# A change to a kernel

A Trainium2 kernel in raw Bass. Each change is traced through the code before it is run; then its result is given, and at the end why.

## The inputs

From the reference program:

~~~python
kernel_name = 'mk_gps_d1_gnn_r8_8db45e'
~~~

The reference program's inputs, by name, type and shape:

~~~text
x: float32 [6250, 512]
src: int32 [100000]
dst: int32 [100000]
L0_gnn_W: float32 [512, 512]
L0_gnn_a_src: float32 [512]
L0_gnn_a_dst: float32 [512]
L0_gnn_bias: float32 [512]
L0_mix_Wqkv: float32 [1536, 512]
L0_mix_temperature: float32 [8, 1, 1]
L0_mix_Wproj: float32 [512, 512]
L0_mix_bproj: float32 [512]
L0_ffn_router_w: float32 [512, 8]
L0_ffn_w1: float32 [8, 512, 256]
L0_ffn_b1: float32 [8, 256]
L0_ffn_w2: float32 [8, 256, 512]
L0_ffn_b2: float32 [8, 512]
L0_ffn_gamma: float32 [8, 512]
L0_ffn_beta: float32 [8, 512]
~~~

## The kernel

This version passes the check below. Parts that the changes do not touch are left out, as marked.

~~~python
from contextlib import ExitStack
import numpy as np
import concourse.bass as bass
from concourse import mybir
F32 = mybir.dt.float32
BF16 = mybir.dt.bfloat16
I32 = mybir.dt.int32
U32 = mybir.dt.uint32
ALU = mybir.AluOpType
ACT = mybir.ActivationFunctionType
AX = mybir.AxisListType
ds = bass.ds
P = 128
N, D, E = 6250, 512, 100000
NT = -(-N // P)
NP = NT * P
CH = 512
TPC = CH // P
VT = 6
HT = VT // 2
VE = VT * P
EP = 136 * VE
ET = EP // P
NC = EP // CH
assert EP >= E + VE and EP % CH == 0
KC = D // P
HD = P // 2
NH = 2 * KC
NE, F = 8, 256
# ... lines 30 to 39 left out
AT_BITS = 10
# ... lines 41 to 69 left out
def tiles(eng, n=NT, r=2):
    assert n % r == 1
    with eng.Fori(0, n // r) as i:
        for s in range(r):
            yield r * i + s, s, i
    yield n - 1, 0, n // r
# ... lines 76 to 80 left out
def lagged(eng, n, depth, last=1, r=2):
    at = lambda tau: tuple((tau - k, (tau - k) % r, (tau - k) // r) if 0 <= tau - k < n else None for k in range(depth + 1))
    lo = depth + (n - last - depth) % r
    for tau in range(lo):
        yield at(tau)
    with eng.Fori(0, (n - last - lo) // r) as i:
        for q in range(r):
            yield tuple((r * i + (lo + q - k), (lo + q - k) % r, i + (lo + q - k) // r) for k in range(depth + 1))
    for tau in range(n - last, n + depth):
        yield at(tau)
class Steps:
    def __init__(self, eng, sem, k):
        self.eng, self.sem, self.k, self.base, self.n = eng, sem, k, 0, 0
# ... lines 94 to 96 left out
    def done(self, ins):
        self.n += 1
        ins.then_inc(self.sem, 1)
    def settle(self):
        self.eng.wait_ge(self.sem, self.base + self.n)
def gps_layer(nc, a, out):
    _, at = const_layout()
    dram = lambda name, shape, dt=F32: nc.dram_tensor(name, shape, dt).ap()
    h_rows = dram("h_rows", [NP, D])
    src_lo = dram("src_lo", [EP], BF16)
# ... lines 107 to 112 stand in the diff
        def sem(name):
            return whole.enter_context(nc.semaphore(name))
        def sb(scope, name, shape, dt=F32):
            return scope.enter_context(nc.sbuf_tensor(name, shape, dt))
        def psum(scope, name, shape=(P, D), dt=F32):
            return scope.enter_context(nc.psum_tensor(name, list(shape), dt))
        held = {}
        def hold(eng, s, value):
            name = str(eng.engine)
            if name not in held:
                held[name] = sem(f"held_{len(held)}")
            eng.wait_ge(s, value)
            eng.sem_inc(held[name], 1)
        cst = sb(whole, "cst", list(a["consts"].shape))
        C = {n: cst[:, lo:hi] for n, (lo, hi) in at.items()}
        router = sb(whole, "router", [P, KC, NE])
        logits = sb(whole, "logits", [P, NT, NE])
        graph = whole.enter_context(ExitStack())
        qT = sb(graph, "qT", [P, KC, NP])
        src_col = sb(graph, "src_col", [P, ET], I32)
        dst_col = sb(graph, "dst_col", [P, ET])
        es_col = sb(graph, "es_col", [P, ET])
        es2_col = sb(graph, "es2_col", [P, ET])
        k_head = sb(graph, "k_head", [P, KC, NH])
        fold_w = sb(graph, "fold_w", [P, KC, D])
        ranges = sb(graph, "ranges", [1, NT * 2], I32)
        w_self = sb(graph, "w_self", [P, NT])
        with ExitStack() as sc:
            wqkv = sb(sc, "wqkv", [P, KC, 3 * D])
            temp = sb(sc, "temp", [P, KC])
# ... lines 143 to 149 stand in the diff
            wg = sb(pj, "wg", [P, KC, D])
            ps = ExitStack()
            w_nat = sb(ps, "w_nat", [P, KC, D])
            avec = sb(ps, "avec", [P, KC, 2])
            dst_i = sb(ps, "dst_i", [P, ET], I32)
            lin_i = sb(ps, "lin_i", [ROWP, EP // ROWP], I32)
            lin_lo = sb(ps, "lin_lo", [ROWP, EP // ROWP], BF16)
            lohi_sb = sb(ps, "lohi_sb", [ROWP, 2, RT])
# ... lines 158 to 161 left out
            loaded = sem("setup_loaded")
            ints = sem("setup_ints")
            saved = sem("setup_saved")
            r_loaded = sem("range_loaded")
            tri = sem("range_offsets")
            with ps:
                u_ps = psum(ps, "u_ps")
                off_ps = psum(ps, "off_ps")
                u_done = sem("u_done")
                with nc.Block() as block:
# ... lines 172 to 192 left out
                    def _(pe):
                        pe.wait_ge(loaded, 144)
                        for k in range(KC):
                            for j in range(KC):
                                last = nc.tensor.matmul(u_ps[:, 2 * k:2 * k + 2], w_nat[:, j, k * P:(k + 1) * P],
                                                        avec[:, j, :], start=(j == 0), stop=(j == KC - 1))
                        last.then_inc(u_done, 1)
                        pe.wait_ge(ints, 19)
                        nc.tensor.matmul(off_ps[0:NT, 0:1], C["before"][0:NT, 0:NT], rout[:, 1:2],
                                         start=True, stop=True).then_inc(tri, 1)
                    @block.vector
                    def _(dve):
# ... lines 205 to 251 left out
                        step.done(nc.vector.scalar_tensor_tensor(rout[:, 0:1], rout[:, 1:2], float(1 << AT_BITS), rout[:, 0:1],
                                                                 ALU.mult, ALU.add))
# ... lines 254 to 259 left out
            with pj:
                XR = 4
                hT = [sb(pj, f"hxnT{s}", [P, KC, P]) for s in (0, 1)]
                front_sems = []
                def psem(name):
                    front_sems.append(pj.enter_context(nc.semaphore(name)))
                    return front_sems[-1]
                with ExitStack() as nm:
                    xb = [sb(nm, f"xb{s}", [P, D]) for s in range(XR)]
# ... lines 269 to 300 stand in the diff
                                    nc.vector.bn_aggr(mv[s][:], bn[s][:]).then_inc(mv_ready, 1)
                                if back:
                                    t, s, i = back
# ... lines 304 to 314 stand in the diff
                            for now, back in lagged(pe, NT, 1, 1, XR):
                                if now:
                                    t, s, i = now
                                    pe.wait_ge(xn_ready, t + 1 + XR)
                                    pe.wait_ge(xnT_ready, t + 1)
                                    for c in range(KC):
                                        last = nc.tensor.transpose(T_ps[s][:, c * P:(c + 1) * P], xn[s][:, c * P:(c + 1) * P], C["ident"])
                                    last.then_inc(T_done, 1)
                                if back:
                                    t, s, i = back
                                    pe.wait_ge(xnT_ready, t + 1 + XR)
                                    pe.wait_ge(e_kept, t + 1)
                                    for c in range(KC):
                                        last = nc.tensor.matmul(e_ps[s][:, 0:2], hT[s % 2][:, c, :], u[:, c, :], start=(c == 0), stop=(c == KC - 1))
                                    last.then_inc(e_done, 1)
                        @block.scalar
                        def _(act):
                            act.sem_inc(xnT_ready, XR)
                            act.sem_inc(e_done, 2)
                            for now, back in lagged(act, NT, 1, 1, XR):
                                if now:
                                    t, s, i = now
                                    act.wait_ge(T_done, t + 1 + XR)
                                    act.wait_ge(xnT_kept, t - 1) if not isinstance(t, int) or t > 1 else None
                                    act.wait_ge(e_done, t + 1)
                                    nc.scalar.copy(hT[s % 2][:].rearrange("p c k -> p (c k)"), T_ps[s][:]).then_inc(xnT_ready, 1)
                                    hold(act, xnT_ready, t + 1 + XR)
                                    nc.scalar.copy(qT[:, :, ds(t * P, P)], hT[s % 2][:]).then_inc(xnT_kept, 1)
                                if back:
# ... lines 344 to 346 left out
                                    nc.scalar.copy(ed_n[:, ds(t, 1)], e_ps[s][:, 1:2]).then_inc(e_kept, 1)
                            act.wait_ge(e_kept, NT + XR)
                            act.wait_ge(xnT_kept, NT)
# ... lines 350 to 358 left out
                lo_in = [sem(f"lo_in{s}") for s in range(4)]
                h_out = [sem(f"h_out{s}") for s in (0, 1)]
                g_in = sem("g_in")
                low_step, fetched, h_done, hb_ready, split = (psem("k_" + n) for n in ("low_step", "fetched", "h_done", "hb_ready", "split"))
                apart, hot_ready, rows_done, rows_free, mask_ready, cols_ready = (psem("k_" + n) for n in (
                    "apart", "hot_ready", "rows_done", "rows_free", "mask_ready", "cols_ready"))
                hot_odd = psem("k_hot_odd")
                with nc.Block() as block:
# ... lines 367 to 393 left out
                    def _(pool):
                        pool.wait_ge(low_step, 2)
                        nc.gpsimd.partition_all_reduce(lows[:, 0:1], lows[:, 1:2], P, bass.bass_isa.ReduceOp.max).then_inc(low_step, 1)
                        for j, s, i, has_node in rounds(pool):
                            if not isinstance(j, int) or j > 0:
                                pool.wait_ge(rows_done, 2 * j - 1 + 2)
                            hold(pool, lo_in[2 * s], 16 * i + 16)
                            nc.gpsimd.tensor_scalar(hot[0][:], lo_row[2 * s][:], C["iota_col"], None, ALU.is_equal).then_inc(hot_ready, 1)
                    @block.scalar
                    def _(act):
                        def fetch(t, s):
                            hold(act, h_done, t + 1)
                            nc.scalar.copy(hT[s][:], qT[:, :, ds(t * P, P)]).then_inc(fetched, 1)
                        act.sem_inc(h_done, 2)
                        fetch(0, 0)
                        for j, s, i, has_node in rounds(act):
                            act.wait_ge(rows_done, 2 * j + 2)
                            act.wait_ge(lo_in[2 * s + 1], 16 * i + 16)
                            nc.scalar.activation(hot[1][:], lo_row[2 * s + 1][:], ACT.Abs, bias=C["minus_col"]).then_inc(apart, 1)
                            if not isinstance(j, int) or j < NT - 1:
                                fetch(j + 1, 1 - s)
                            act.wait_ge(apart, j + 1)
                            nc.scalar.activation(hot[1][:], hot[1][:], ACT.Relu, bias=C["ones"], scale=-1.0).then_inc(hot_odd, 1)
# ... lines 417 to 438 left out
                    def _(dve):
# ... lines 440 to 453 left out
                        nc.vector.tensor_scalar(lows[:, 1:2], lows[:, 0:1], -1.0, None, ALU.mult).then_inc(low_step, 1)
                        dve.wait_ge(g_in, 16)
                        def masks(c, b):
                            cols = hi_col[:, ds(c * LT, LT)].unsqueeze(2).broadcast_to([P, LT, NT])
                            hold(dve, cols_ready, c + 1)
                            nc.vector.tensor_tensor(mask[b][:], cols, C["iota_row"][:, 0:NT].unsqueeze(1).broadcast_to([P, LT, NT]),
                                                    ALU.is_equal).then_inc(mask_ready, 1)
                        def picks(c, b):
                            dve.wait_ge(mask_ready, c + 1)
                            dve.wait_ge(rows_done, c + 3)
                            nc.vector.tensor_tensor(prod[b][:], mask[b][:], row_ps[b][:, 0:LT * NT].rearrange("p (j n) -> p j n", n=NT), ALU.mult).then_inc(rows_free, 1)
# ... lines 465 to 481 left out
                        nc.vector.tensor_scalar(hi_col[:], es_col[:], lows[:, 0:1], None, ALU.add).then_inc(low_step, 1)
                        dve.wait_ge(low_step, 4)
                with nc.Block() as block:
                    @block.gpsimd
                    def _(pool):
                        for one in front_sems:
                            pool.sem_clear(one)
            def load_ranges(eng, t, n):
                _, found = nc.values_load_multi_w_load_instructions(ranges[:, ds(2 * t, n + 1)], [eng.engine], min_val=0, max_val=max(ET // VT + 1 << AT_BITS, NT * ET),
                                                                    skip_runtime_bounds_check_because="each part is asserted below")
                out, visits_to = [], nc.s_assert_within(eng.snap(found[1] & 0xFFFF), 0, NT * (ET // VT))
                for k in range(n):
                    first = nc.s_assert_within(eng.snap(found[2 * k] & ((1 << AT_BITS) - 1)), 0, ET - 2 * VT)
                    count = nc.s_assert_within(eng.snap(found[2 * k] >> AT_BITS), 2, ET // VT)
                    out.append((first, visits_to, nc.s_assert_within(eng.snap((visits_to + count) & 0xFFFF), 2, NT * (ET // VT))))
                    visits_to = out[-1][2]
                return out
            def visit_ranges(eng):
                second = []
                def of(t):
                    if second:
                        return second.pop()
                    both = load_ranges(eng, t, 1 if isinstance(t, int) else 2)
                    second.extend(both[1:])
                    return both[0]
                return of
# ... lines 508 to 518 stand in the diff
                peak, above = sb(pk, "peak", [P, NT]), sb(pk, "above", [P, NT])
                tmp = sb(pk, "tmp", [P, 2, NT])
                pq = sb(pk, "pq", [P, 2, NT])
# ... lines 522 to 540 stand in the diff
                    def _(sp):
                        sp.dma_start(pbias[:], a["pbias"].partition_broadcast(P)).then_inc(pb_in, 16)
                        for s in (0, 1):
                            sp.sem_inc(rest_out[s], 16)
                        for now, back in lagged(sp, NT, 1):
                            if now:
# ... lines 547 to 580 stand in the diff
                        dve.sem_inc(topped, 2)
                        nc.vector.tensor_scalar(above[:], es_n[:], lows[:, 0:1], None, ALU.add).then_inc(fin, 1)
                        def low_half(h):
                            return slice(h * HT, (h + 1) * HT)
                        for t, s, i in tiles(dve):
                            first, start, stop = range_of(t)
                            if not isinstance(t, int) or t > 0:
# ... lines 588 to 596 stand in the diff
                                    for j in range(h * HT, h * HT + HT):
                                        put = nc.vector.tensor_scalar(masked[:, j, :], window[:], dst_col[:, ds(at_tile + j, 1)], hi_col[:, ds(at_tile + j, 1)],
                                                                       ALU.is_equal, ALU.mult)
# ... lines 600 to 608 stand in the diff
                            nc.vector.tensor_tensor(by_node[:, ds(t, 1), :], folded[:, 0:1, :], folded[:, 2:3, :], ALU.max).then_inc(fold_step, 1)
                        for g in range(0, NT, 4):
                            n = min(4, NT - g)
                            dve.wait_ge(turned, g // 4 + 1)
                            nc.vector.tensor_reduce(peak[:, g:g + n], turn_ps[g // 4 % 2][:, 0:n * P].rearrange("p (t e) -> p t e", e=P), AX.X, ALU.max).then_inc(peaked, 1)
                        steps = Steps(dve, fin, 0)
                        steps.n = 1
                        def step(ins):
                            steps.done(ins)
                            steps.settle()
                        dve.wait_ge(peaked, -(-NT // 4))
                        es, ed = es_n[:], ed_n[:]
                        dve.wait_ge(fin, 1)
                        step(nc.vector.tensor_tensor(peak[:], peak[:], above[:], ALU.max))
                        step(nc.vector.scalar_tensor_tensor(tmp[:, 0, :], peak[:], lows[:, 0:1], ed, ALU.subtract, ALU.add))
                        step(nc.vector.scalar_tensor_tensor(peak[:], tmp[:, 0, :], 0.2, tmp[:, 0, :], ALU.mult, ALU.max))
                        step(nc.vector.tensor_tensor(pq[:, 0, :], ed, peak[:], ALU.subtract))
                        step(nc.vector.scalar_tensor_tensor(pq[:, 1, :], ed, 0.2, peak[:], ALU.mult, ALU.subtract))
                        step(nc.vector.tensor_tensor(tmp[:, 0, :], es, pq[:, 0, :], ALU.add))
                        step(nc.vector.scalar_tensor_tensor(tmp[:, 1, :], es, 0.2, pq[:, 1, :], ALU.mult, ALU.add))
                        step(nc.vector.tensor_tensor(tmp[:, 0, :], tmp[:, 0, :], tmp[:, 1, :], ALU.max))
                        nc.vector.tensor_copy(tmp[:, 1, :], tmp[:, 0, :]).then_inc(pq_ready, 1)
                        dve.wait_ge(pq_done, 1)
                    @block.scalar
# ... lines 633 to 691 stand in the diff
                                pe.wait_ge(peaked, g // 4 - 1)
# ... lines 693 to 730 stand in the diff
            e_pos = sb(ag, "e_pos", [P, 2, HT, P])
            e_neg = sb(ag, "e_neg", [P, 2, HT, P])
            e_top = sb(ag, "e_top", [P, 2, HT, P])
            W = sb(ag, "W", [P, VT, P])
            w_sum = sb(ag, "w_sum", [P, VT, P])
            w_total = sb(ag, "w_total", [P, P])
            window = sb(ag, "window", [P, P])
            pqb = [sb(ag, f"pqb{s}", [P, 2, P]) for s in (0, 1)]
            capped = sb(ag, "capped", [NH, P])
            den = sb(ag, "den", [P, NH])
            wide = [sb(ag, f"wide{s}", [P, D]) for s in (0, 1)]
            qd = [sb(ag, f"qd{s}", [P, KC, P]) for s in (0, 1)]
            own, xr, mixed, part, x2, xf = ([sb(ag, f"a_{n}{s}", [P, D]) for s in (0, 1)] for n in ("own", "xr", "mixed", "part", "x2", "xf"))
            o, below, eo, xfT = (sb(ag, f"a_{n}", [P, D]) for n in ("o", "below", "eo", "xfT"))
            rs, sd, mv = ([sb(ag, f"a_{n}{s}", [P, 2]) for s in (0, 1)] for n in ("rs", "sd", "mv"))
# ... lines 746 to 749 left out
            row_in = [sem(f"row_in{j}") for j in range(VT)]
            pq_in, own_in, x2_out, xf_out = ([sem(f"{n}{s}") for s in (0, 1)] for n in ("pq_in", "own_in", "x2_out", "xf_out"))
            window_ready, router_in, landed, idx_ready = (sem("a_" + n) for n in ("window_ready", "router_in", "landed", "idx_ready"))
            e_ready, top_ready, w_ready, row_used, summed, half_summed, total_ready = (sem("a_" + n) for n in (
                "e_ready", "top_ready", "w_ready", "row_used", "summed", "half_summed", "total_ready"))
            den_done, cap_ready, turned, inv_ready, wide_ready, spread_done, qd_ready, y_done, s_done = (sem("a_" + n) for n in (
                "den_done", "cap_ready", "turned", "inv_ready", "wide_ready", "spread_done", "qd_ready", "y_done", "s_done"))
            rs_step, mixed_ready, part_ready, o_ready, elu_step, x2_step, x2_ready = (sem("a_" + n) for n in (
                "rs_step", "mixed_ready", "part_ready", "o_ready", "elu_step", "x2_step", "x2_ready"))
            bn_ready, mv_ready, var_ready, rstd_ready, nm_ready, xf_ready, T_done, xfT_ready, l_done, l_copied = (sem("a_" + n) for n in (
                "bn_ready", "mv_ready", "var_ready", "rstd_ready", "nm_ready", "xf_ready", "T_done", "xfT_ready", "l_done", "l_copied"))
            with nc.Block() as block:
                @block.sync
                def _(sp):
# ... lines 764 to 770 left out
                    for now, back, _, _, back4, _, back6 in lagged(sp, NT, 6):
# ... lines 772 to 781 left out
                        if back6:
                            t, s, i = back6
                            sp.wait_ge(xf_ready, t + 3)
                            sp.dma_start(xf_rows[ds(t * P, P), 0:D], xf[s][:]).then_inc(xf_out[s], 16)
                        if now:
                            t, s, i = now
                            first, start, stop = range_of(t)
# ... lines 789 to 800 left out
                def _(pool):
                    range_of = visit_ranges(pool)
                    for now, _, _, back3 in lagged(pool, NT, 3):
                        if now:
                            t, s, i = now
                            first, start, stop = range_of(t)
# ... lines 807 to 820 left out
                def _(act):
# ... lines 822 to 829 left out
                    for now, _, back2, _, back4, back5, back6 in lagged(act, NT, 6, 3):
                        if now:
                            t, s, i = now
                            hold(act, pq_in[s], 32 * i + 32)
                            first, start, stop = range_of(t)
# ... lines 835 to 878 left out
                def _(pe):
# ... lines 880 to 902 left out
                        nc.tensor.matmul(s_ps[:, 0:1], w_total[:], C["ones"], start=True, stop=True).then_inc(s_done, 1)
                    def visit(v, s, opens):
                        for j in range(VT):
                            pe.wait_ge(w_ready, VT * v + j + 1)
                            pe.wait_ge(row_in[j], 16 * v + 16)
                            nc.tensor.matmul(acc_ps[s][:], W[:, j, :], G[j][:], start=(opens and j == 0), stop=(j == VT - 1),
                                             skip_group_check=True).then_inc(row_used, 1)
# ... lines 910 to 914 left out
                    for now, back, _, _, back4, back5 in lagged(pe, NT, 5, 4):
                        if now:
                            t, s, i = now
                            first, start, stop = range_of(t)
# ... lines 919 to 954 left out
                def _(dve):
# ... lines 956 to 1013 left out
                    for now, back, back2, back3 in lagged(dve, NT, 3, 3):
                        if now:
                            t, s, i = now
                            first, start, stop = range_of(t)
# ... lines 1018 to 1079 left out
        with ExitStack() as ex:
# ... lines 1081 to 1087 left out
            PK = 8
# ... lines 1089 to 1092 left out
            with ExitStack() as ro:
                top, first, dif = sb(ro, "top_logit", [P, 2, NT]), sb(ro, "first", [P, NT]), sb(ro, "dif", [P, 2, NT])
                rest, spare = sb(ro, "rest", [P, NT, NE]), sb(ro, "spare", [P, NT, NE])
# ... lines 1096 to 1117 left out
                    sem("r_" + n) for n in ("step", "dif_ready", "exp_ready", "picks_ready", "picks_counted", "lo_ready", "hi_ready", "row_named",
                                            "tile_named", "hot_used"))
                with nc.Block() as block:
                    @block.sync
                    def _(sp):
                        sp.wait_ge(nobody_ready, 1)
                        for b in (NP, NP + P):
                            sp.dma_start(xf_rows[b:b + P, :], nobody[:]).then_inc(kept, 16)
                            sp.dma_start(out[b:b + P, :], nobody[:, 0:D]).then_inc(kept, 16)
                        sp.wait_ge(weight_ready, 1)
                        sp.dma_start(xf_rows[0:NP, D:D + NE].rearrange("(t p) e -> p t e", p=P), weight[:]).then_inc(kept, 16)
                        sp.wait_ge(kept, 80)
                    @block.gpsimd
                    def _(pool):
                        nc.gpsimd.memset(nobody[:], 0.0).then_inc(nobody_ready, 1)
                        for dst, src in ((w1[:], a["w1"]), (w2[:], a["w2"]), (b1[:], a["b1"]), (b2[:], a["b2"].partition_broadcast(P)),
                                         (gamma[:], a["gamma"].partition_broadcast(P)), (beta[:], a["beta"].partition_broadcast(P))):
                            nc.gpsimd.dma_start(dst, src).then_inc(weights_in, 16)
                        for c in range(NT // QT):
                            b = c % 2
                            pool.wait_ge(hi_ready, c + 1)
                            if c >= 2:
                                pool.wait_ge(hot_used, c - 1)
                            for k in (0, 1):
                                last = nc.gpsimd.tensor_scalar(named[b][:, k, :, 0, :], hot_hi[b][:, k], C["row_no"], None, ALU.mult)
                            last.then_inc(row_named, 1)
                    @block.scalar
                    def _(act):
                        act.wait_ge(dif_ready, 1)
                        nc.scalar.activation(dif[:, 1, :], dif[:, 0, :], ACT.Exp).then_inc(exp_ready, 1)
                        for c in range(NT // QT):
                            b = c % 2
                            act.wait_ge(hi_ready, c + 1)
                            if c >= 2:
                                act.wait_ge(hot_used, c - 1)
                            for j in range(QT):
                                last = nc.scalar.activation(named[b][:, :, j, 1, :], hot_hi[b][:, :, j, :], ACT.Copy, scale=float(c * QT + j))
                            last.then_inc(tile_named, 1)
                    @block.tensor
                    def _(pe):
                        flat = lambda v: v.rearrange("p t e -> p (t e)")
                        pe.wait_ge(picks_ready, 1)
                        nc.tensor.matmul(ahead_ps[:, 0:NT * NE], C["before"], flat(picked_by[:]), start=True, stop=True)
                        nc.tensor.matmul(count_ps[:, 0:NT * NE], C["ones_row"], flat(picked_by[:]), start=True, stop=True).then_inc(picks_counted, 1)
                        for c in range(NT // QT):
                            b = c % 2
                            pe.wait_ge(lo_ready, c + 1)
                            pe.wait_ge(row_named, c + 1)
                            pe.wait_ge(tile_named, c + 1)
                            for k in (0, 1):
                                for j in range(QT):
                                    last = nc.tensor.matmul(token_ps[:, 0:2 * ST], hot_lo[b][:, k, j, :], named[b][:, k, j].rearrange("p o s -> p (o s)"),
                                                            start=(c + k + j == 0), stop=(c == NT // QT - 1 and k == 1 and j == QT - 1))
                            last.then_inc(hot_used, 1)
                    @block.vector
                    def _(dve):
# ... lines 1174 to 1234 left out
                        for c in range(NT // QT):
# ... lines 1236 to 1240 left out
                            for hot, of, w, ready in ((hot_hi, hi, ST, hi_ready), (hot_lo, lo, P, lo_ready)):
                                for k in (0, 1):
                                    last = V.tensor_tensor(hot[b][:, k], iota16[:, 0:w].unsqueeze(1).broadcast_to([P, QT, w]),
# ... lines 1244 to 1266 left out
            with ExitStack() as ep:
# ... lines 1268 to 1282 left out
                def with_experts(eng, steps):
                    assert (ST - 1) % R8 == 0 and R8 == PK
                    found = None
                    for n, lags in enumerate(steps):
# ... lines 1287 to 1291 left out
                        def expert(back, at=n % PK + 4, both=found):
                            one = both[(at - back) // PK] >> (at - back) % PK * (NE.bit_length() - 1)
# ... lines 1294 to 1477 left out
def lay_out(inputs):
# ... lines 1479 to 1482 left out
    temp = f("L0_mix_temperature").reshape(KC, 2)
# ... lines 1484 to 1508 left out
~~~

## The check

Each version is built for the chip and then run in the instruction-level simulator with its race detector on. The run must end, and the outputs must be finite and agree with the reference within bounds. A version can fail by a data race, a semaphore race, a deadlock, NaN or inf, wrong values, a read of memory that it has not written, or a refusal by the build. The simulator fills memory that was never written with NaN and refuses most reads of bytes that still belong to an earlier tile.

## Change 1, to the kernel above

~~~diff
--- before.py
+++ after.py
@@ -107,6 +107,7 @@
     lo_hi = dram("lo_hi", [2, ET])
     ranges_d = dram("ranges_d", [NT, 2], I32)
     pq_rows = dram("pq_rows", [2, NP])
+    xn_rows = dram("xn_rows", [NP, D])
     res_rows = dram("res_rows", [NP, D])
     xf_rows = dram("xf_rows", [NP + 2 * P, D + NE])
     with ExitStack() as whole:
@@ -143,7 +144,6 @@
             hi_col = sb(sc, "hi_col", [P, ET])
             es_n, ed_n = sb(sc, "es_n", [P, NT]), sb(sc, "ed_n", [P, NT])
             lows = sb(sc, "lows", [P, 2])
-            ln_keep = sb(sc, "ln_keep", [P, NT, 2])
             wproj_in = sem("wproj_in")
             pj = sc.enter_context(ExitStack())
             u = sb(pj, "u", [P, KC, 2])
@@ -269,32 +269,41 @@
                     bn, mv, sd = ([sb(nm, f"{n}{s}", [P, w]) for s in range(XR)] for n, w in (("bn", 6), ("mv", 2), ("sd", 2)))
                     xn = [sb(nm, f"xn{s}", [P, D]) for s in range(XR)]
                     T_ps, e_ps = ([psum(nm, f"{n}{s}") for s in range(XR)] for n in ("T_ps", "e_ps"))
-                    x_in = [sem(f"x_in{s}") for s in range(XR)]
-                    x_free, bn_ready, mv_ready, rstd_ready, xn_ready, T_done, xnT_ready, xnT_kept, e_done, e_kept, ln_kept = (psem("n_" + n) for n in (
-                        "x_free", "bn_ready", "mv_ready", "rstd_ready", "xn_ready", "T_done", "xnT_ready", "xnT_kept", "e_done", "e_kept", "ln_kept"))
+                    x_in, xn_out = ([sem(f"{n}{s}") for s in range(XR)] for n in ("x_in", "xn_out"))
+                    bn_ready, mv_ready, rstd_ready, xn_ready, T_done, xnT_ready, xnT_kept, e_done, e_kept = (psem("n_" + n) for n in (
+                        "bn_ready", "mv_ready", "rstd_ready", "xn_ready", "T_done", "xnT_ready", "xnT_kept", "e_done", "e_kept"))
                     with nc.Block() as block:
                         @block.sync
                         def _(sp):
                             sp.sem_inc(xn_ready, XR)
-                            for t, s, i in tiles(sp, NT, XR):
-                                sp.wait_ge(xn_ready, t + 1)
-                                sp.dma_start(xb[s][:], a["x"][ds(t * P, P), :]).then_inc(x_in[s], 16)
+                            for s in range(XR):
+                                sp.sem_inc(xn_out[s], 16)
+                            for now, _, _, _, back4 in lagged(sp, NT, XR, 1, XR):
+                                if now:
+                                    t, s, i = now
+                                    sp.wait_ge(xn_ready, t + 1)
+                                    sp.dma_start(xb[s][:], a["x"][ds(t * P, P), :]).then_inc(x_in[s], 16)
+                                if back4:
+                                    t, s, i = back4
+                                    sp.wait_ge(xn_ready, t + 1 + XR)
+                                    sp.dma_start(xn_rows[ds(t * P, P), :], xn[s][:]).then_inc(xn_out[s], 16)
+                            for s in range(XR):
+                                sp.wait_ge(xn_out[s], 16 * (len(range(s, NT, XR)) + 1))
                         @block.gpsimd
                         def _(pool):
                             for t, s, i in tiles(pool, NT, XR):
                                 pool.wait_ge(mv_ready, t + 1)
-                                pool.wait_ge(ln_kept, t + 1)
+                                pool.wait_ge(xn_ready, t + 1)
                                 nc.gpsimd.tensor_tensor(sd[s][:, 0:1], mv[s][:, 1:2], C["ln_eps"], ALU.add).then_inc(rstd_ready, 1)
                                 pool.wait_ge(rstd_ready, 2 * t + 1)
                                 nc.gpsimd.tensor_tensor(sd[s][:, 1:2], sd[s][:, 0:1], C["minus_half"], ALU.pow).then_inc(rstd_ready, 1)
                         @block.vector
                         def _(dve):
-                            dve.sem_inc(ln_kept, XR)
                             dve.sem_inc(T_done, XR)
                             for now, back in lagged(dve, NT, 1, 1, XR):
                                 if now:
                                     t, s, i = now
-                                    dve.wait_ge(ln_kept, t + 1)
+                                    dve.wait_ge(xn_ready, t + 1)
                                     dve.wait_ge(x_in[s], 16 * i + 16)
                                     nc.vector.bn_stats(bn[s][:], xb[s][:]).then_inc(bn_ready, 1)
                                     hold(dve, bn_ready, t + 1)
@@ -304,11 +313,9 @@
                                     dve.wait_ge(mv_ready, t + 1)
                                     dve.wait_ge(T_done, t + 1)
                                     dve.wait_ge(rstd_ready, 2 * t + 2)
+                                    dve.wait_ge(xn_out[s], 16 * i + 16)
                                     nc.vector.tensor_scalar(xn[s][:], xb[s][:], mv[s][:, 0:1], sd[s][:, 1:2],
                                                             ALU.subtract, ALU.mult).then_inc(xn_ready, 1)
-                                    nc.vector.tensor_scalar(ln_keep[:, ds(t, 1), 0], sd[s][:, 1:2], 1.0, None, ALU.add)
-                                    nc.vector.scalar_tensor_tensor(ln_keep[:, ds(t, 1), 1], mv[s][:, 0:1], -1.0, sd[s][:, 1:2],
-                                                                   ALU.mult, ALU.mult).then_inc(ln_kept, 1)
                         @block.tensor
                         def _(pe):
                             pe.sem_inc(e_kept, XR)
@@ -508,11 +515,9 @@
             def tile_of(eng, first, start):
                 offset = eng.snap(first - start * VT)
                 return lambda v: nc.s_assert_within(eng.snap(v * VT + offset), 0, ET - VT)
-            kvp = sc.enter_context(ExitStack())
-            kv_ps, ks_ps = psum(kvp, "kv_ps"), psum(kvp, "ks_ps")
             with ExitStack() as pk:
                 masked = sb(pk, "masked", [P, VT, P])
-                top = [sb(pk, f"top{s}", [P, VT, P]) for s in (0, 1)]
+                top = sb(pk, "top", [P, VT, P])
                 folded = sb(pk, "folded", [P, HT, P])
                 by_node = sb(pk, "by_node", [P, NT, P])
                 window = sb(pk, "p_window", [P, P])
@@ -522,19 +527,27 @@
                 pqT = sb(pk, "pqT", [NT, 2, P])
                 xnT = [sb(pk, f"pxnT{s}", [P, KC, P]) for s in (0, 1)]
                 kb = [sb(pk, f"kb{s}", [P, D]) for s in (0, 1)]
-                vb = [fold_w[:, s, :] for s in (0, 1)]
+                normed = [fold_w[:, s, :] for s in (0, 1)]
                 rest = [fold_w[:, 2 + s, :] for s in (0, 1)]
+                k_sum = sb(pk, "k_sum", [P, D])
+                ks_sb = sb(pk, "ks_sb", [P, KC])
+                apart = sb(pk, "apart", [P, KC, P])
+                wproj, by_dim = wqkv[:, :, 0:D], wqkv[:, :, D:2 * D]
+                abT = kb[0][:].rearrange("p (c k) -> p c k", c=KC)
                 pbias = sb(pk, "pbias", [P, D])
                 zb = sb(pk, "zb16", [1, D], BF16)
-                ln_now = sb(pk, "ln_now", [P, 2])
-                k_ps, v_ps, q_ps, pq_ps = (psum(pk, n) for n in ("k_ps", "v_ps", "q_ps", "pq_ps"))
+                n_ps = [psum(pk, f"n_ps{c}") for c in range(KC)]
+                k_ps, q_ps = (psum(pk, n) for n in ("k_ps", "q_ps"))
+                pq_ps = k_ps
                 turn_ps = [psum(pk, f"turn_ps{s}") for s in (0, 1)]
-                xnT_ready, k_done, v_done, q_done, kb_ready, vb_ready, q_ready, kv_done, zeroed = (sem("p_" + n) for n in (
-                    "xnT_ready", "k_done", "v_done", "q_done", "kb_ready", "vb_ready", "q_ready", "kv_done", "zeroed"))
-                half_ready, win_ready, topped, top_clear, fold_step, turned, peaked, fin = (sem("s_" + n) for n in (
-                    "half_ready", "win_ready", "topped", "top_clear", "fold_step", "turned", "peaked", "fin"))
+                xnT_ready, k_done, q_done, kb_ready, q_ready, n_done, ks_added, zeroed = (sem("p_" + n) for n in (
+                    "xnT_ready", "k_done", "q_done", "kb_ready", "q_ready", "n_done", "ks_added", "zeroed"))
+                n_closed, n_copied, kv_done, scaled, ab_ready, fold_done, folded_in = (sem("f_" + n) for n in (
+                    "n_closed", "n_copied", "kv_done", "scaled", "ab_ready", "fold_done", "folded_in"))
+                half_ready, win_ready, topped, fold_step, turned, peaked, fin = (sem("s_" + n) for n in (
+                    "half_ready", "win_ready", "topped", "fold_step", "turned", "peaked", "fin"))
                 pq_ready, pq_done, pq_out = sem("pq_ready"), sem("pq_done"), sem("pq_out")
-                x_in, rest_out = ([sem(f"r_{n}{s}") for s in (0, 1)] for n in ("x_in", "rest_out"))
+                x_in, xn_in, rest_out = ([sem(f"r_{n}{s}") for s in (0, 1)] for n in ("x_in", "xn_in", "rest_out"))
                 pb_in, rest_step, rest_ready = (sem("r_" + n) for n in ("pb_in", "rest_step", "rest_ready"))
                 with nc.Block() as block:
                     @block.sync
@@ -547,34 +560,37 @@
                                 t, s, i = now
                                 sp.wait_ge(rest_out[s], 16 * i + 16)
                                 sp.dma_start(rest[s][:], a["x"][ds(t * P, P), :]).then_inc(x_in[s], 16)
+                                sp.wait_ge(n_done, t + 1)
+                                sp.dma_start(normed[s][:], xn_rows[ds(t * P, P), :]).then_inc(xn_in[s], 16)
                             if back:
                                 t, s, i = back
                                 sp.wait_ge(rest_ready, t + 1)
                                 sp.dma_start(res_rows[ds(t * P, P), :], rest[s][:]).then_inc(rest_out[s], 16)
                         sp.wait_ge(rest_out[0], 16 * (NT // 2 + 2))
                         sp.wait_ge(rest_out[1], 16 * (NT // 2 + 1))
+                        sp.wait_ge(q_ready, NT + 2)
+                        sp.dma_start(wproj, a["wproj"]).then_inc(wproj_in, 16)
                         sp.wait_ge(pq_done, 1)
                         sp.dma_start(pq_rows.rearrange("k (t p) -> t k p", p=P), pqT[:]).then_inc(pq_out, 16)
                         sp.wait_ge(pq_out, 17)
                     @block.gpsimd
                     def _(pool):
                         nc.gpsimd.memset(zb[:], 0.0).then_inc(zeroed, 1)
-                        for s in (0, 1):
-                            nc.gpsimd.memset(top[s][:], 0.0).then_inc(top_clear, 1)
+                        nc.gpsimd.memset(k_sum[:], 0.0).then_inc(ks_added, 2)
                         pool.wait_ge(pb_in, 16)
                         nc.gpsimd.tensor_scalar(pbias[:], pbias[:], -1.0, None, ALU.add).then_inc(rest_step, 1)
                         for t, s, i in tiles(pool):
-                            hold(pool, x_in[s], 16 * i + 16)
-                            hold(pool, rest_step, 3 * t + 1)
-                            nc.gpsimd.tensor_copy(ln_now[:], ln_keep[:, ds(t, 1), :].rearrange("p o k -> p (o k)")).then_inc(rest_step, 1)
-                            hold(pool, rest_step, 3 * t + 2)
-                            nc.gpsimd.tensor_scalar(rest[s][:], rest[s][:], ln_now[:, 0:1], ln_now[:, 1:2], ALU.mult, ALU.add).then_inc(rest_step, 1)
-                            pool.wait_ge(rest_step, 3 * t + 3)
+                            pool.wait_ge(x_in[s], 16 * i + 16)
+                            pool.wait_ge(xn_in[s], 16 * i + 16)
+                            nc.gpsimd.tensor_tensor(rest[s][:], rest[s][:], normed[s][:], ALU.add).then_inc(rest_step, 1)
+                            pool.wait_ge(rest_step, t + 2)
                             nc.gpsimd.tensor_tensor(rest[s][:], rest[s][:], pbias[:], ALU.add).then_inc(rest_ready, 1)
-                            pool.sem_inc(rest_step, 1)
-                            if not isinstance(t, int):
-                                hold(pool, fold_step, 3 * t + 1)
-                                nc.gpsimd.memset(top[s][:], 0.0).then_inc(top_clear, 1)
+                            pool.wait_ge(kb_ready, t + 3)
+                            pool.wait_ge(ks_added, t + 2)
+                            nc.gpsimd.tensor_tensor(k_sum[:], k_sum[:], kb[s][:], ALU.add).then_inc(ks_added, 1)
+                        for c in range(KC):
+                            pool.wait_ge(scaled, c + 1)
+                            nc.gpsimd.tensor_tensor(abT[:, c, :], apart[:, c, :], C["same_head"], ALU.mult).then_inc(ab_ready, 1)
                     @block.vector
                     def _(dve):
                         range_of = visit_ranges(dve)
@@ -588,9 +604,14 @@
                                 hold(dve, fold_step, 3 * t)
                             nc.vector.tensor_scalar(window[:], C["iota_row"], C["tile_start"][:, ds(t, 1)], None, ALU.add).then_inc(win_ready, 1)
                             hold(dve, win_ready, t + 1)
-                            hold(dve, top_clear, t + 1)
+                            for h in (0, 1):
+                                for j in range(h * HT, h * HT + HT):
+                                    put = nc.vector.tensor_scalar(top[:, j, :], window[:], dst_col[:, ds(first + j, 1)], hi_col[:, ds(first + j, 1)],
+                                                                   ALU.is_equal, ALU.mult)
+                                put.then_inc(topped, 1)
+                            dve.sem_inc(half_ready, 2)
                             tile_at = tile_of(dve, first, start)
-                            with dve.Fori(start, stop) as v:
+                            with dve.Fori(start + 1, stop) as v:
                                 at_tile = tile_at(v)
                                 for h in (0, 1):
                                     hold(dve, topped, 2 * v + h + 1)
@@ -600,9 +621,9 @@
                                     put.then_inc(half_ready, 1)
                                 for h in (0, 1):
                                     hold(dve, half_ready, 2 * v + h + 1)
-                                    nc.vector.tensor_tensor(top[s][:, low_half(h), :], top[s][:, low_half(h), :], masked[:, low_half(h), :], ALU.max).then_inc(topped, 1)
+                                    nc.vector.tensor_tensor(top[:, low_half(h), :], top[:, low_half(h), :], masked[:, low_half(h), :], ALU.max).then_inc(topped, 1)
                             hold(dve, topped, 2 * stop + 2)
-                            nc.vector.tensor_tensor(folded[:], top[s][:, 0:HT, :], top[s][:, HT:VT, :], ALU.max).then_inc(fold_step, 1)
+                            nc.vector.tensor_tensor(folded[:], top[:, 0:HT, :], top[:, HT:VT, :], ALU.max).then_inc(fold_step, 1)
                             dve.wait_ge(fold_step, 3 * t + 1)
                             nc.vector.tensor_tensor(folded[:, 0, :], folded[:, 0, :], folded[:, 1, :], ALU.max).then_inc(fold_step, 1)
                             hold(dve, fold_step, 3 * t + 2)
@@ -633,59 +654,84 @@
                     def _(act):
                         def fetch(t, s):
                             hold(act, kb_ready, t + 1)
-                            hold(act, vb_ready, t + 1)
                             hold(act, q_ready, t + 1)
                             nc.scalar.copy(xnT[s][:], qT[:, :, ds(t * P, P)]).then_inc(xnT_ready, 1)
-                        for one in (kb_ready, vb_ready, q_ready):
+                        for one in (kb_ready, q_ready):
                             act.sem_inc(one, 2)
                         fetch(0, 0)
                         for t, s, i in tiles(act):
                             act.wait_ge(k_done, t + 1)
-                            act.wait_ge(kv_done, t + 1)
+                            act.wait_ge(n_done, t + 1)
+                            act.wait_ge(ks_added, t + 1)
                             nc.scalar.activation(kb[s][:], k_ps[:], ACT.Relu).then_inc(kb_ready, 1)
                             if not isinstance(t, int):
                                 fetch(t + 1, 1 - s)
-                            act.wait_ge(v_done, t + 1)
-                            nc.scalar.copy(vb[s][:], v_ps[:]).then_inc(vb_ready, 1)
                             hold(act, q_done, t + 1)
                             hold(act, xnT_ready, t + 1)
                             nc.scalar.activation(qT[:, :, ds(t * P, P)], q_ps[:].rearrange("p (c k) -> p c k", c=KC), ACT.Relu).then_inc(q_ready, 1)
                         act.wait_ge(q_ready, NT + 2)
+                        for c in range(KC):
+                            act.wait_ge(n_closed, c + 1)
+                            nc.scalar.copy(by_dim[:, c, :], n_ps[c][:]).then_inc(n_copied, 1)
+                        act.wait_ge(kv_done, 1)
+                        nc.scalar.copy(ks_sb[:], q_ps[:, 0:KC]).then_inc(n_copied, 1)
+                        act.wait_ge(kv_done, KC + 1)
+                        for c in range(KC):
+                            nc.scalar.activation(apart[:, c, :], k_ps[:, c * P:(c + 1) * P], ACT.Copy, scale=temp[:, c:c + 1]).then_inc(scaled, 1)
+                        act.wait_ge(n_copied, KC + 1)
+                        for c in range(KC):
+                            nc.scalar.activation(k_head[:, c, :], C["head_of_row"][:, c * NH:(c + 1) * NH], ACT.Copy, scale=ks_sb[:, c:c + 1]).then_inc(folded_in, 1)
+                        act.wait_ge(rest_out[0], 16 * (NT // 2 + 2))
+                        act.wait_ge(rest_out[1], 16 * (NT // 2 + 1))
+                        for c in range(KC):
+                            act.wait_ge(fold_done, c + 1)
+                            nc.scalar.copy(fold_w[:, c, :], n_ps[c][:]).then_inc(folded_in, 1)
+                        act.wait_ge(folded_in, 2 * KC)
                         act.wait_ge(pq_ready, 1)
                         nc.scalar.activation(w_self[:], tmp[:, 1, :], ACT.Exp).then_inc(pq_out, 1)
                         act.wait_ge(pq_ready, 2)
                         nc.scalar.copy(pqT[:].rearrange("t k p -> t (k p)"), pq_ps[0:NT, 0:2 * P]).then_inc(pq_done, 1)
                     @block.tensor
                     def _(pe):
-                        pe.sem_inc(kv_done, 2)
+                        pe.sem_inc(n_done, 2)
                         pe.wait_ge(zeroed, 1)
-                        nc.tensor.matmul(kv_ps[:], zb[:, 0:P], zb[:], start=True, stop=False, skip_group_check=True)
-                        nc.tensor.matmul(ks_ps[:, 0:KC], zb[:, 0:P], zb[:, 0:KC], start=True, stop=False, skip_group_check=True)
+                        for c in range(KC):
+                            nc.tensor.matmul(n_ps[c][:], zb[:, 0:P], zb[:], start=True, stop=False, skip_group_check=True)
                         for t, s, i in tiles(pe):
                             pe.wait_ge(xnT_ready, t + 1)
                             pe.wait_ge(kb_ready, t + 2)
                             for c in range(KC):
                                 last = nc.tensor.matmul(k_ps[:], xnT[s][:, c, :], wqkv[:, c, D:2 * D], start=(c == 0), stop=(c == KC - 1))
                             last.then_inc(k_done, 1)
-                            pe.wait_ge(vb_ready, t + 2)
-                            for c in range(KC):
-                                last = nc.tensor.matmul(v_ps[:], xnT[s][:, c, :], wqkv[:, c, 2 * D:3 * D], start=(c == 0), stop=(c == KC - 1))
-                            last.then_inc(v_done, 1)
                             pe.wait_ge(q_ready, t + 2)
                             for j in range(KC):
                                 for c in range(KC):
                                     last = nc.tensor.matmul(q_ps[:, j * P:(j + 1) * P], wqkv[:, c, j * P:(j + 1) * P], xnT[s][:, c, :],
                                                             start=(c == 0), stop=(c == KC - 1))
                             last.then_inc(q_done, 1)
+                            pe.wait_ge(xn_in[s], 16 * i + 16)
                             pe.wait_ge(kb_ready, t + 3)
-                            pe.wait_ge(vb_ready, t + 3)
                             for c in range(KC):
-                                cs = slice(c * P, (c + 1) * P)
-                                nc.tensor.matmul(kv_ps[:, cs], vb[s][:, cs], kb[s][:, cs], start=False, stop=False, skip_group_check=True)
-                                last = nc.tensor.matmul(ks_ps[:, c:c + 1], kb[s][:, cs], C["ones"], start=False, stop=False, skip_group_check=True)
+                                last = nc.tensor.matmul(n_ps[c][:], normed[s][:, c * P:(c + 1) * P], kb[s][:], start=False, stop=False, skip_group_check=True)
+                            last.then_inc(n_done, 1)
+                        for c in range(KC):
+                            nc.tensor.matmul(n_ps[c][:], zb[:, 0:P], zb[:], start=False, stop=True, skip_group_check=True).then_inc(n_closed, 1)
+                        pe.wait_ge(ks_added, NT + 2)
+                        pe.wait_ge(q_ready, NT + 2)
+                        for c in range(KC):
+                            last = nc.tensor.matmul(q_ps[:, c:c + 1], k_sum[:, c * P:(c + 1) * P], C["ones"], start=True, stop=True)
+                        last.then_inc(kv_done, 1)
+                        pe.wait_ge(n_copied, KC)
+                        for c in range(KC):
+                            cs = slice(c * P, (c + 1) * P)
+                            for k in range(KC):
+                                last = nc.tensor.matmul(k_ps[:, cs], wqkv[:, k, 2 * D + c * P:2 * D + (c + 1) * P], by_dim[:, k, cs],
+                                                        start=(k == 0), stop=(k == KC - 1))
                             last.then_inc(kv_done, 1)
-                        nc.tensor.matmul(kv_ps[:], zb[:, 0:P], zb[:], start=False, stop=True, skip_group_check=True)
-                        nc.tensor.matmul(ks_ps[:, 0:KC], zb[:, 0:P], zb[:, 0:KC], start=False, stop=True, skip_group_check=True)
+                        pe.wait_ge(wproj_in, 16)
+                        for c in range(KC):
+                            pe.wait_ge(ab_ready, c + 1)
+                            nc.tensor.matmul(n_ps[c][:], abT[:, c, :], wproj[:, c, :], start=True, stop=True).then_inc(fold_done, 1)
                         pe.wait_ge(fold_step, 3 * NT)
                         for g in range(0, NT, 4):
                             if g >= 8:
@@ -693,38 +739,10 @@
                             for t in range(g, min(g + 4, NT)):
                                 last = nc.tensor.transpose(turn_ps[g // 4 % 2][:, (t - g) * P:(t - g + 1) * P], by_node[:, t, :], C["ident"])
                             last.then_inc(turned, 1)
+                        pe.wait_ge(scaled, KC)
                         pe.wait_ge(pq_ready, 1)
                         nc.tensor.transpose(pq_ps[0:NT, 0:P], pq[:, 0, :], C["ident"])
                         nc.tensor.transpose(pq_ps[0:NT, P:2 * P], pq[:, 1, :], C["ident"]).then_inc(pq_ready, 1)
-            with ExitStack() as fo:
-                abT = sb(fo, "abT", [P, KC, P])
-                ks_sb = sb(fo, "ks_sb", [P, KC])
-                wproj = sb(fo, "wproj", [P, KC, D])
-                fold_ps = [psum(fo, f"fold_ps{c}") for c in range(KC)]
-                fold_dve, fold_pe = sem("fold_dve"), sem("fold_pe")
-                with nc.Block() as block:
-                    @block.sync
-                    def _(sp):
-                        sp.dma_start(wproj[:], a["wproj"]).then_inc(wproj_in, 16)
-                    @block.vector
-                    def _(dve):
-                        for c in range(KC):
-                            nc.vector.scalar_tensor_tensor(abT[:, c, :], kv_ps[:, c * P:(c + 1) * P], temp[:, c:c + 1],
-                                                           C["same_head"], ALU.mult, ALU.mult).then_inc(fold_dve, 1)
-                        nc.vector.tensor_copy(ks_sb[:], ks_ps[:, 0:KC]).then_inc(fold_dve, 1)
-                        dve.wait_ge(fold_dve, KC + 1)
-                        for c in range(KC):
-                            nc.vector.tensor_scalar(k_head[:, c, :], C["head_of_row"][:, c * NH:(c + 1) * NH], ks_sb[:, c:c + 1], None, ALU.mult)
-                        for c in range(KC):
-                            dve.wait_ge(fold_pe, c + 1)
-                            nc.vector.tensor_copy(fold_w[:, c, :], fold_ps[c][:])
-                    @block.tensor
-                    def _(pe):
-                        pe.wait_ge(wproj_in, 16)
-                        for c in range(KC):
-                            pe.wait_ge(fold_dve, c + 1)
-                            nc.tensor.matmul(fold_ps[c][:], abT[:, c, :], wproj[:, c, :],
-                                             start=True, stop=True).then_inc(fold_pe, 1)
         with ExitStack() as ag:
             G = [sb(ag, f"rows{j}", [P, D]) for j in range(VT)]
             idx = sb(ag, "idx", [P, VT], I32)
~~~

### Trace

1. Hunks in order.
- New DRAM `xn_rows`; `ln_keep` removed.
- Front block: `xn_out[4]` added, `x_free`/`ln_kept` removed, `sync` uses `lagged(sp, NT, XR, 1, XR)`, Pool and DVE wait on `xn_ready`.
- Peak block: single `top`, `normed` in `fold_w` slots 0 and 1, `k_sum`, `ks_sb`, `apart`, `n_ps[4]`; `abT` aliases `kb[0]`, `wproj`/`by_dim` alias `wqkv`, `pq_ps` aliases `k_ps`.
- Sync loads `normed` and `wproj`; Pool sums `kb` and masks `abT`; the DVE's first visit writes `top` directly; ACT and PE do the fold; the fold block is gone.

2. Front `sync` loop. NT=49, XR=4, so lo = 4 + 44%4 = 4: static tau 0..3, eleven trips of four, then tau 48..52. At tau=4 it waits `xn_ready>=5` (4 initial plus tile 0), loads xb[0], then stores tile 0. At tau=52 it needs 53 = 4+49. DVE waits `xn_out[s] >= 16*i+16`: for t=4 that is 32, meaning 16 initial plus the store of tile 0. The final wait for s=0 is 16*14 = 224, 16 plus 13 stores. The store of t-4 needs nothing of tile t, so no cycle arises.

3. Does `xn_ready` replace `ln_kept` for mv and sd? At tile t, `xn_ready>=t+1` means the tensor_scalar of t-4 has completed, now the last reader of `mv[s]` and `sd[s]`. It also waited for Pool through `rstd_ready`. The initial 4 comes from sync before it issues any load, and no DVE increment can precede a load, so no wait is met by a wrong increment.

4. PSUM in the peak block: n_ps 4 + k_ps + q_ps + turn_ps 2 = 8 banks of 2 KiB, and kvp is gone. Full, and it fits.

5. SBUF growth: k_sum 2048 + ks_sb 16 + apart 2048 = 4112, minus top 3072, ln_now 8 and ln_keep 392, is +640 bytes. The printed tensors sum to 1696 (router, logits) + 122316 (graph) + 28256 (sc) + 50856 (pk) = 203124. Against about 212,800 this leaves about 9,700 for `cst`, whose width is left out. Likely fits.

6. Sync, peak block. At tile t: `rest_out[s]>=16i+16` says rest t-2 was stored, so Pool's read of `normed[s]` is done. `n_done>=t+1` (initial 2) says PE finished with it too. Could waiting for n_done(t-2) before storing rest t-1 lock up? n_done(t-2) needs kb(t-2), which needs ks_added for t-4 and loads already issued. No cycle. The DRAM reads of `xn_rows` follow the final `xn_out` waits of an earlier block.

7. Pool. `memset(k_sum).then_inc(ks_added, 2)`: the first add waits >=2; tile t waits t+2; the end is 51, matching PE's `NT + 2`. The Trainium skill's overview says compute semaphores go by 1, yet other printed compute increments are all 1, so this is the first 2 on an engine instruction. Whether the builder forbids it is not settled by any printed line; the sequencer's `sem_inc` already uses 2, 4 and 16. It stays as residual risk. `rest_step`: pbias gives 1, tile t's first add gives t+2, and the wait is t+2. All Pool operands are SBUF.

8. ACT and kb. Writing kb[s] at t needs k_done t, n_done (PE read of t-2 finished) and ks_added (Pool read of t-2 finished). `fetch` no longer waits for V, and xnT readers are now only k and q matmuls, covered by `kb_ready` and `q_ready`. PE's k matmul at t waits for kb t-1, so k_ps is free.

9. Algebra. Old kv[c] = sum v[:,c]ᵀ k[:,c], with v = xn·Wv. New n_ps[c] = normed[:,c]ᵀ·kb, and k_ps[:,cs] = sum over k of Wv[k,cs]ᵀ·N[k,cs]: the same product. Old residual x(1+rstd) − mean·rstd = x + xn, matching the new add. ks = k_sumᵀ·ones is also the same. Each n_ps bank is opened once by a start=True zero matmul and only later matmuls accumulate, so the PSUM bits hold.

10. Tail aliases.
- `by_dim` overwrites the K weights after `n_closed`, and PE's k matmuls come before it in order.
- `wproj` lands in columns 0:D after `q_ready>=51`, past the last q matmul; columns are disjoint from `by_dim`.
- `q_ps[:,0:KC]` is written after `q_ready>=51`; k_ps after `kb_ready>=51` was awaited.
- `abT` over kb[0]: Pool waits `scaled`, behind kv_done, behind PE's n matmuls and ks_added 51.
- `fold_w`: ACT waits for both rest_out totals, 16+25*16 = 416 = 16*26 and 400 = 16*25, then fold_done. Slots 0 and 1 were last read by PE (before) and Pool (before rest_out).
- `pq_ps` over k_ps: PE waits `scaled>=4`.
- n_ps reuse by the fold comes after n_copied 4.

11. Operands: ACT `Copy` with a [P,1] scale pointer is a form that ScalarE takes; reads are PSUM or SBUF, writes SBUF fp32. `ks_sb` is read after `n_copied>=KC+1`.

12. DVE `top`. The first visit writes all six slots with tile index first+j, equal to v*VT+first−start*VT at v=start. topped rises to 2+2(start+1), and half_ready by 2 via sem_inc after `fold_step` 3t held, so earlier increments are in. At v=start+1, h=0 needs topped 2start+3, which is the first put; h=1 needs 2start+4. half_ready must reach 2start+3: one genuine increment. The final hold is 2*stop+2. count is at least 2, so the loop is not empty. Does losing the zero seed matter? Every slot is eq times hi_col, zero for a mismatch and non-negative after the shift, and `above` is joined later. Reuse of `top` next tile follows the fold through `fold_step`.

13. Global progress: DVE peak waits on turned; PE reaches it after wproj_in, ab_ready and scaled. None of these needs DVE. Semaphores kept to the end grow by about nine; their total is not printed.

14. Weighing: no ordering fault, algebra fault or lockup emerged. The riskiest access is `abT` over `kb[0]`, closed by `pool.wait_ge(scaled, c + 1)` behind `pe.wait_ge(ks_added, NT + 2)`. What remains is build risk: the increment of 2, semaphore count, SBUF. A pass is expected.

Verdict before the run: it passes the check (chance of passing: 80 in 100).

### Result

The version passed the check. It also gave the right result on a Trainium2 chip.

## Why change 1 passed

A near version failed with a data race:

~~~text
PsumBankConflict: PSUM bank conflict (core 0): Activation READ(k_ps) and the earlier PE WRITE(k_ps) both use PSUM bank 4, partitions 0-31, and nothing orders them: the earlier instruction is PE instruction #4254 and engine Activation is only synchronized with PE instructions through #4245.
Prior Instruction I-2667 :  PE Matmult out=[dt.float32@k_ps_set+384:[[512, 128], [1, 128]]] in=[dt.float32@wqkv_set+896:[[6144, 128], [1, 128]], dt.float32@wqkv_set+1408:[[6144, 128], [1, 128]]] start_tensor_calc=True stop_tensor_calc=False tile_size=(128, 128) tile_position=(0, 0) 
[cut]
~~~

From that version to this one:

~~~diff
--- before.py
+++ after.py
@@ -676,6 +676,6 @@
                         act.wait_ge(kv_done, 1)
                         nc.scalar.copy(ks_sb[:], q_ps[:, 0:KC]).then_inc(n_copied, 1)
+                        act.wait_ge(kv_done, KC + 1)
                         for c in range(KC):
-                            act.wait_ge(kv_done, c + 2)
                             nc.scalar.activation(apart[:, c, :], k_ps[:, c * P:(c + 1) * P], ACT.Copy, scale=temp[:, c:c + 1]).then_inc(scaled, 1)
                         act.wait_ge(n_copied, KC + 1)
~~~

All four scaled copies read `k_ps`, and all four column groups of that tensor share one PSUM bank. PE writes group c with `last.then_inc(kv_done, 1)`. The ones-matmuls gave 1, so group c brings `kv_done` to c+2 and all groups are complete only at 5.

The passing version has ACT wait `act.wait_ge(kv_done, KC + 1)`, that is 5, before the first scaled copy out of `k_ps`. PE then writes the bank again only for `pq_ps`, after `pe.wait_ge(scaled, KC)`.

The near version waited `kv_done, c + 2` inside the loop. That orders ACT behind the columns it reads, but not behind PE's matmuls into the later columns. The message shows this: the PE write at `k_ps_set+384` is group 3. Its weights start at `wqkv_set+1408` and its moving data at `wqkv_set+896`, and it is the opening matmul of the group. ACT was synchronized only through #4245, before #4254. Which of the four reads it was is not printed; it is likely one of an earlier group.

The deciding rule is in the Trainium skill's PSUM page and in the message: two engines may not touch one bank and quadrant at once, even at disjoint columns. The page says the chip raises an error and that colliding reads mostly return wrong data. The near version on a chip: not run.

The trace in hindsight. The forecast was right. 

No step tested the deciding place. Step 10 has `pq_ps` over `k_ps` closed by `scaled>=4` and puts `abT` "behind kv_done", but never asks whether ACT reads `k_ps` while PE still fills other columns of that bank. Step 14 names `abT` over `kb[0]` as the riskiest access instead.

The pass settles the doubts of steps 5, 7 and 13: SBUF space, the increment of 2 on `ks_added`, and the semaphore total. Step 5 left the width of `cst` open; step 12's non-negative `hi_col` leans partly on left-out lines.

To carry over. When one engine reads column groups of a PSUM tensor while PE fills the others, check that the first read waits for the last write into that bank, or that PE's later writes into that bank wait for the reads; a wait for the group it reads alone is not enough.
